# A change to a kernel

A Trainium2 kernel in Tile. Each change is traced through the code before it is run; then its result is given, and at the end why.

## The inputs

From the reference program:

~~~python
kernel_name = 'mk_hybrid_d1_jaxref_r4_5c62de'
~~~

The reference program's inputs, by name, type and shape:

~~~text
L0_attn_a_x: float32 [4, 512, 512]
L0_attn_a_gamma: float32 [512]
L0_attn_a_beta: float32 [512]
L0_attn_a_W1: float32 [128, 512]
L0_attn_a_b1: float32 [128]
L0_attn_a_W2: float32 [64, 128]
L0_attn_a_b2: float32 [64]
L0_attn_a_W3: float32 [1, 64]
L0_attn_a_b3: float32 [1]
L0_attn_a_Wqkv: float32 [192, 512]
L0_attn_a_bqkv: float32 [192]
L0_attn_a_Wout: float32 [512, 64]
L0_attn_a_bout: float32 [512]
L0_attn_b_W_attn: float32 [512, 1536]
L0_attn_b_W_proj: float32 [512, 512]
L0_attn_b_lambda_q1: float32 [512]
L0_attn_b_lambda_k1: float32 [512]
L0_attn_b_lambda_q2: float32 [512]
L0_attn_b_lambda_k2: float32 [512]
L0_ffn_w_gate_up: float32 [4096, 512]
L0_ffn_w_down: float32 [512, 2048]
~~~

## The kernel

This version passes the check below. Parts that the changes do not touch are left out, as marked.

~~~python
import heapq
from contextlib import ExitStack
import numpy as np
import concourse.bass as bass
import concourse.tile as tile
from concourse import mybir
from concourse._compat import with_exitstack
from concourse.masks import make_identity
F32 = mybir.dt.float32
F16 = mybir.dt.float16
I32 = mybir.dt.int32
U32 = mybir.dt.uint32
AF = mybir.ActivationFunctionType
ALU = mybir.AluOpType
AX = mybir.AxisListType
PSUM = bass.MemoryType.PSUM
DRAM = bass.MemoryType.DRAM
B, S, D = 4, 512, 512
NT = S // 128
KK = D // 128
INTER = 2048
NC = INTER // 128
TOPK = 51
ROUNDS = (TOPK + 7) // 8
GROUPS = (13, 13, 13, 12)
PAUSE = 1.0
EPS = 1e-5
R_BUFS = 8
LEAD = 6
SX = 2.0 ** 10
PK_G, PK_B, PK_B1, PK_B2, PK_W3, PK_B3, PK_M1, PK_M2, PK_N = 0, 4, 8, 9, 10, 11, 12, 13, 14
def _size(dt):
    return 2 if dt == F16 else 4
class Plan:
    STICK = 8.0
    DRAIN = 0.1
    PERIOD = 3.41333
    LAG = {"PE": 0.2, "ACT": 0.135, "DVE": 0.12, "POOL": 0.06, "SP": 0.1}
    class Engine:
        def __init__(self, plan, key, eng):
            self.plan, self.key, self.eng = plan, key, eng
        def __getattr__(self, op):
            return lambda *a, **k: self.plan.add(self.key, self.eng, op, a, k)
    def __init__(self, nc):
        self.tasks, self.tiles, self.tags = [], {}, {}
        self.behind = ((), 0.0)
        self.pause = {}
        E = mybir.EngineType
        self.kinds = {"PE": E.PE, "ACT": E.Activation, "DVE": E.DVE, "POOL": E.Pool, "SP": E.SP}
        engs = (("PE", nc.tensor), ("ACT", nc.scalar), ("DVE", nc.vector), ("POOL", nc.gpsimd), ("SP", nc.sync))
        self.engines = [self.Engine(self, k, e) for k, e in engs]
    @staticmethod
    def free(ap):
        n = 1
        for d in list(ap.shape)[1:]:
            n *= d
        return n
    def cost(self, key, op, a, k):
        free = self.free
        if key == "PE":
            n, m = free(a[0]), free(a[1])
            f32 = a[1].dtype == F32
            if op == "transpose":
                return n / 1200 + 0.0025, 128, 0
            w = 32 if m <= 32 else 64 if m <= 64 else 128
            t = (n / 1200 + 0.0027) * 2 if f32 else n / 2400 + 0.0027
            if w < 128:
                t += 0.024 if f32 else 0.012
            return t, w, (a[0].start_partition() or 0) // w if w < 128 else 0
        if key == "SP":
            return 0.48, 0, 0
        aps = [x for x in a if hasattr(x, "tensor")]
        n = max(free(x) for x in aps)
        ptrs = sum(free(x) == 1 for x in list(a[1:]) + list(k.values()) if hasattr(x, "tensor"))
        psum = any(x.space == PSUM for x in aps)
        if key == "ACT":
            if op == "copy":
                t = 0.04 if psum else 0.08 + (0.29 if n > 600 else 0)
            elif "accum_out" in k:
# ... lines 80 to 83 left out
        elif key == "DVE":
            fast = op in ("tensor_scalar", "tensor_copy") and not psum
            if op == "reciprocal":
                t = 0.055 + n * 0.0064
# ... lines 88 to 104 left out
    def span(ap):
        item = _size(ap.dtype)
        dims = list(ap.ap)
        lo = ap.offset
        if ap.space == DRAM:
            return 0, 1, lo * item, (lo + sum(s * (n - 1) for s, n in dims) + 1) * item
        p0 = ap.start_partition()
        lo -= p0 * dims[0][0] if lo >= dims[0][0] and dims[0][0] else 0
        return p0, p0 + ap.shape[0], lo * item, (lo + sum(s * (n - 1) for s, n in dims[1:]) + 1) * item
    def add(self, key, eng, op, a, k):
        i = len(self.tasks)
        deps, tiles = set(), []
        outs = [a[0]] + ([k["accum_out"]] if "accum_out" in k else [])
        ins = [x for x in list(a[1:]) + [v for n, v in k.items() if n != "accum_out"]]
        ins = [x.ap if isinstance(x, bass.IndirectOffsetOnAxis) else x for x in ins]
        for write, group in ((False, ins), (True, outs)):
            for x in group:
                if not hasattr(x, "tensor"):
                    continue
                name = x.tensor.name
                t = self.tiles.get(name)
                if t is None:
                    tag = getattr(x.tensor, "cap_key", None)
                    if tag is not None:
                        bufs = x.tensor.bufs or x.tensor.tag_meta.bufs
                        self.tags.setdefault(tag, [bufs, []])[1].append(name)
                    t = self.tiles[name] = {"tag": tag, "hist": [], "tasks": set()}
                tiles.append(name)
                r = self.span(x)
                keep = []
                for h in t["hist"]:
                    (p0, p1, b0, b1), j, w = h
                    hit = p0 < r[1] and r[0] < p1 and b0 < r[3] and r[2] < b1
                    if hit and (w or write):
                        if j != i:
                            deps.add(j)
                        if write and r[0] <= p0 and p1 <= r[1] and r[2] <= b0 and b1 <= r[3]:
                            continue
                    keep.append(h)
                keep.append((r, i, write))
                t["hist"] = keep
                t["tasks"].add(i)
        for j in self.behind[0]:
            deps.add(j)
            self.pause[j, i] = self.behind[1]
        self.behind = ((), 0.0)
        cost, width, col = self.cost(key, op, a, k)
        self.tasks.append((key, eng, op, a, k, deps, set(tiles), cost, width, col))
    def run(self, rank, edges, pre, tags, back=False, stick=0.0):
        tasks = self.tasks
        n = len(tasks)
        tags = {k: (b, list(reversed(t))) for k, (b, t) in tags.items()}
        left = {m: len(t["tasks"]) for m, t in self.tiles.items()}
        tagged = {m: t["tag"] for m, t in self.tiles.items()}
        waits = [pre[i] + sum(tagged[m] is not None for m in t[6]) for i, t in enumerate(tasks)]
        ready = [0.0] * n
        start = [0.0] * n
# ... lines 162 to 173 left out
        P = self.PERIOD
        def settle(i, t):
            if t > ready[i]:
                ready[i] = t
            waits[i] -= 1
            if not waits[i]:
                heapq.heappush(soon[tasks[i][0]], (ready[i], i))
        def place(tag, t):
            if tags[tag][1]:
                for j in self.tiles[tags[tag][1].pop()]["tasks"]:
                    settle(j, t)
        for tag, (bufs, _) in tags.items():
# ... lines 186 to 241 left out
    def issue(self, tc, rounds=5):
        tasks = self.tasks
        n = len(tasks)
        after, before = [[] for _ in range(n)], [[] for _ in range(n)]
        npre, nsuc = [0] * n, [0] * n
        self.xfer = [0.0] * n
        for i, t in enumerate(tasks):
            if t[2] == "dma_start":
                self.xfer[i] = self.free(t[3][0]) * t[3][0].shape[0] * _size(t[3][0].dtype) / 300e3
        for j, t in enumerate(tasks):
            for i in t[5]:
                k, kj = tasks[i][0], t[0]
                lag = 0.0 if k == kj == "PE" else self.LAG[k] + (0.05 if kj in ("PE", "POOL") else 0.0)
                if tasks[i][2] == "indirect_dma_start":
                    lag = 1.5
                lag = self.pause.get((i, j), lag)
                after[i].append((j, lag))
                before[j].append((i, lag + (1.6 + self.xfer[i] if self.xfer[i] else 0.0)))
                npre[j] += 1
                nsuc[i] += 1
        rank, t = [], 0.0
        for task in tasks:
            rank.append(t)
            if task[0] == "PE":
                t += task[7] * task[8] / 128
        best = None
        for r in range(rounds + 1):
            key = {m: min(rank[i] for i in t["tasks"]) for m, t in self.tiles.items()}
            tags = {k: (b, sorted(ms, key=key.get) if r else ms) for k, (b, ms) in self.tags.items()}
            order, start, length = self.run(rank, after, npre, tags, stick=self.STICK)
            if best is None or length < best[0]:
                best = (length, order)
            if r == rounds:
                break
            end = [start[i] + tasks[i][7] for i in range(n)]
            key = {m: max(end[i] for i in t["tasks"]) for m, t in self.tiles.items()}
            tags = {k: (b, sorted(ms, key=key.get, reverse=True)) for k, (b, ms) in self.tags.items()}
            _, bs, _ = self.run([-e for e in end], before, nsuc, tags, True)
            rank = [-(bs[i] + tasks[i][7]) for i in range(n)]
        order = best[1]
        with tc.manual_schedule(engines=set(self.kinds.values())):
            for i in order:
                _, eng, op, a, k = tasks[i][:5]
                getattr(eng, op)(*a, **k)
@with_exitstack
def hybrid_block(ctx: ExitStack, tc: tile.TileContext, I, out):
    nc = tc.nc
    plan = Plan(nc)
    T, A, V, P, SP = plan.engines
    ps = ctx.enter_context(tc.tile_pool(name="ps", bufs=3, space=PSUM))
    dram = ctx.enter_context(tc.tile_pool(name="dram", bufs=1, space=DRAM))
    cpool = ctx.enter_context(tc.tile_pool(name="const", bufs=1))
    pp = ctx.enter_context(tc.tile_pool(name="pairs", bufs=2))
    fp = ctx.enter_context(tc.tile_pool(name="ffn", bufs=2))
    def const(name, shape, dt=F32, pool=None):
        return (pool or cpool).tile(shape, dt, name=name, tag=name)
    def zt(name):
        return ps.tile([128, 512], F32, name=name, tag="z", bufs=7)
    def pzt(name):
        return ps.tile([128, 512], F32, name=name, tag="z", bufs=7)
    def simt(name):
        return ps.tile([128, 512], F32, name=name, tag="sim", bufs=1)
    def acct(name):
        return ps.tile([128, 512], F32, name=name, tag="z", bufs=7)
    def wtmp(name):
        return fp.tile([128, 512], F32, name=name, tag="pt", bufs=5)
    def mm(o, l, r, st, sp):
        T.matmul(o, l, r, start=st, stop=sp)
    ident = const("ident", [128, 128])
# ... lines 311 to 324 left out
    xa_d = [dram.tile([128, NT, D], F32, name=f"xa{b}", tag=f"xa{b}") for b in range(B)]
    kv_d = [dram.tile([S, 128], F32, name=f"kv{b}", tag=f"kv{b}") for b in range(B)]
    wf_d = [dram.tile([128, 2, 1536], F16, name=f"wf{c}", tag=f"wf{c}") for c in range(NC)]
    wx_d = [dram.tile([128, 2, 2, 512], F16, name=f"wx{c}", tag=f"wx{c}") for c in range(8)]
# ... lines 329 to 331 left out
    s_gu, s_d, s_a, s_p, s_w = (sc[:, i : i + 1] for i in range(5))
    c_tanh, c_down, c_exp, c_proj, c_kv, w_up, w_dn, c_nexp = (sc[:, i : i + 1] for i in range(5, 13))
    w2s = const("w2s", [128, 2, 64], F16)
    def top(dst, src, n):
        w = fp.tile([128, 4, 128], F32, name="diag", tag="ft", bufs=2)
        z = zt("top")
        for i in range(n):
            V.tensor_scalar(w[:, i, :], ident, src[:, i : i + 1], None, ALU.mult)
        mm(z[:, 0 : n * 128], ones, w[:, 0:n, :], True, True)
        V.tensor_reduce(dst, z[:, 0 : n * 128].rearrange("p (a n) -> p a n", n=128), AX.X, ALU.max)
    def pow2(dst, src, n):
        top(dst, src, n)
        d = dst.bitcast(I32)
        V.tensor_scalar(dst, dst, 1e-36, None, ALU.max)
        V.tensor_scalar(d, d, 0x7F800000, 1, ALU.bitwise_and, ALU.logical_shift_right)
        V.tensor_scalar(d, d, 127 << 22, None, ALU.add)
        V.tensor_scalar(d, d, 0x7F800000, None, ALU.bitwise_and)
    def rsqrt(y, x, u):
        yi = y.bitcast(I32)
        V.tensor_scalar(yi, x.bitcast(I32), 1, None, ALU.logical_shift_right)
        V.tensor_scalar(yi, yi, -1, 0x5F3759DF, ALU.mult, ALU.add)
        for _ in range(4):
            V.tensor_tensor(u, y, y, ALU.mult)
            V.scalar_tensor_tensor(u, u, -0.5, x, ALU.mult, ALU.mult)
            V.scalar_tensor_tensor(y, u, 1.5, y, ALU.add, ALU.mult)
    def prep_w2():
        b1 = pk[:, PK_B1 : PK_B1 + 1]
        V.scalar_tensor_tensor(ab1, b1, -1.0, b1, ALU.mult, ALU.max)
        j2 = fp.tile([128, 64], F32, name="j2", tag="ft", bufs=2)
        n1 = const("n1", [128, 1], pool=fp)
        A.activation(j2, w2t, AF.Square, accum_out=n1)
        pow2(pw[:, 4:5], n1, 1)
        V.reciprocal(ipw[:, 4:5], pw[:, 4:5])
        V.tensor_scalar(s_w, ipw[:, 4:5], 2.0 ** 12, None, ALU.mult)
        V.tensor_scalar(w_up, ipw[:, 4:5], 2.0 ** 26, None, ALU.mult)
        V.tensor_scalar(w_dn, pw[:, 4:5], 2.0 ** -26, None, ALU.mult)
        wn = fp.tile([128, 64], F32, name="w2n", tag="ft", bufs=2)
        V.tensor_scalar(wn, w2t, s_w, -1.0, ALU.mult, ALU.mult)
        V.tensor_copy(w2s[:, 0, :], wn)
        V.tensor_tensor(w2s[:, 1, :], wn, w2s[:, 0, :], ALU.subtract)
    def prep_scales():
        n2 = const("n2", [128, 68], pool=fp)
        loads = [I["wgu"][t * 128 : (t + 1) * 128] for t in range(32)]
# ... lines 375 to 383 left out
        nm = const("nm4", [128, 4], pool=fp)
# ... lines 385 to 396 left out
    def prep_lambda():
        yield 0
        dt_ = fp.tile([128, 2], F32, name="ldot", tag="ldot", bufs=1)
# ... lines 400 to 406 left out
        ev = fp.tile([128, 2], F32, name="lexp", tag="lexp", bufs=1)
        P.tensor_tensor(ev, ebase, dt_, ALU.pow)
        lm = fp.tile([128, 4], F32, name="lmv", tag="lmv", bufs=1)
# ... lines 410 to 422 left out
    def split(name, hi, lo, src, s):
        w = fp.tile([128, 512], F32, name=name, tag="pt", bufs=5)
        SP.dma_start(w, src)
        A.activation(hi, w, AF.Copy, scale=s)
        V.scalar_tensor_tensor(lo, w, s, hi, ALU.mult, ALU.subtract)
    def layernorm(name, src, dst, tiles):
        n, t0 = len(tiles), tiles[0]
        st = fp.tile([128, n, 6], F32, name=name + "st", tag="lnst", bufs=2)
        mv = fp.tile([128, n, 2], F32, name=name + "mv", tag="lnmv", bufs=2)
        rs = fp.tile([128, 4, n], F32, name=name + "rs", tag="lnrs", bufs=2)
        for i, t in enumerate(tiles):
            V.bn_stats(st[:, i, :], src[:, t, :])
        for i in range(n):
            V.bn_aggr(mv[:, i, :], st[:, i, :])
        V.tensor_scalar(rs[:, 0, :], mv[:, :, 1], EPS, SX ** -2.0, ALU.add, ALU.mult)
        rsqrt(rs[:, 1, :], rs[:, 0, :], rs[:, 3, :])
        V.scalar_tensor_tensor(rs[:, 2, :], mv[:, :, 0], -1.0, rs[:, 1, :], ALU.mult, ALU.mult)
        for i, t in enumerate(tiles):
            A.activation(dst[:, t, :], src[:, t, :], AF.Identity, scale=rs[:, 1, i : i + 1], bias=rs[:, 2, i : i + 1])
    st_a = {}
    def phase_a(b):
# ... lines 444 to 456 left out
        st = fp.tile([128, NT, 6], F32, name=f"ln0_{b}st", tag="lnst", bufs=2)
        mv = fp.tile([128, NT, 2], F32, name=f"ln0_{b}mv", tag="lnmv", bufs=2)
        rs = fp.tile([128, 8, NT], F32, name=f"ln0_{b}rs", tag="lnrs", bufs=2)
        n = 2 if b == 0 else NT
        for t0 in range(0, NT, n):
# ... lines 462 to 484 left out
        for k in range(KK):
# ... lines 486 to 488 left out
            gk, bk = pk[:, PK_G + k : PK_G + k + 1], pk[:, PK_B + k : PK_B + k + 1]
            if b == 0 and k % 2:
                V.tensor_scalar(xn[:, k, :], tp, gk, bk, ALU.mult, ALU.add)
            else:
                A.activation(xn[:, k, :], tp, AF.Identity, scale=gk, bias=bk)
            yield 1
        hp = zt(f"hp{b}")
        for k in range(KK):
            mm(hp, w1t[:, k, :], xn[:, k, :], k == 0, k == KK - 1)
        m1 = pp.tile([128, 8], F32, name=f"hm{b}", tag="hm", bufs=3)
        V.tensor_reduce(m1[:, 0:1], hp, AX.X, ALU.max, apply_absolute_value=True)
        V.tensor_tensor(m1[:, 0:1], m1[:, 0:1], ab1, ALU.add)
        top(m1[:, 1:2], m1[:, 0:1], 1)
# ... lines 502 to 507 left out
        V.tensor_scalar(m1[:, 6:7], m1[:, 3:4], pk[:, PK_B1 : PK_B1 + 1], None, ALU.mult)
        tr = bigt(f"ht{b}")
        tr, hc = tr[:, 0:2], tr[:, 2:4]
        A.activation(hc[:, 0, :], hp, AF.Copy, scale=m1[:, 3:4])
        A.activation(hc[:, 1, :], hp, AF.Identity, scale=m1[:, 3:4], bias=m1[:, 6:7])
        V.tensor_scalar(tr.bitcast(I32), hc.bitcast(I32), -8192, None, ALU.bitwise_and)
        hw = pp.tile([128, 2, S], F32, name=f"hw{b}", tag="hw", bufs=2)
        hv = hw.bitcast(F16).rearrange("p a (n t) -> p a n t", t=2)
        A.copy(hv[:, :, :, 1], tr)
        V.tensor_tensor(hv[:, :, :, 0], hc, tr, ALU.subtract)
        yield 4
        zp = zt(f"zp{b}")
        av = hw[:, 1, :].bitcast(F16).rearrange("p (g s k t) -> p g s k t", s=2, k=16, t=2)
        for n, (w, t) in enumerate(((0, 0), (1, 1), (0, 1))):
            for s in range(2):
                mm(zp[64 * s : 64 * s + 64, 0:256], w2s[:, w, :], av[:, :, s, :, t], n == 0, n == 2)
        zb = pp.tile([128, 256], F32, name=f"zb{b}", tag="zb", bufs=2)
        V.tensor_scalar(zb, zp[:, 0:256], -1.0, m1[:, 4:5], ALU.mult, ALU.add)
        w3 = pp.tile([128, 47], F32, name=f"w3{b}", tag="w3", bufs=3)
# ... lines 527 to 529 left out
        q = pp.tile([128, NT, 64], F32, name=f"q{b}", tag="q", bufs=3)
        kv = fp.tile([128, NT, 128], F32, name=f"kvs{b}", tag="pt", bufs=5)
        for t in range(NT):
            qp = zt(f"qp{b}_{t}")
            for k in range(KK):
                mm(qp[:, 0:192], xn[:, k, t * 128 : (t + 1) * 128], wqkv[:, k, :], k == 0, k == KK - 1)
            V.tensor_tensor(q[:, t, :], qp[:, 0:64], bqkv[:, 0:64], ALU.add)
            V.tensor_tensor(kv[:, t, :], qp[:, 64:192], bqkv[:, 64:192], ALU.add)
            yield 1
        SP.dma_start(kv_d[b].rearrange("(t p) e -> p t e", p=128), kv)
        st_a[b] = (hw, zb, w3, q)
    sims = {}
    row = [0]
    gathered = []
    topks = []
    def pair_group(b, it, k, g):
        hw, zb, _, _ = st_a[b]
        i1 = it * 128 + g * 32 + k
        m = pp.tile([128, 2, S], F32, name=f"m{b}_{i1}", tag="m", bufs=4)
        z = acct(f"z{b}_{i1}") if b == 0 and g % 2 else pzt(f"z{b}_{i1}")
        r = pp.tile([128, S], F32, name=f"r{b}_{i1}", tag="r", bufs=R_BUFS)
        V.tensor_scalar(m[:, 0, :], hw[:, 0, :], hw[:, 1, i1 : i1 + 1], None, ALU.min)
        V.tensor_scalar(m[:, 1, :], hw[:, 0, :], hw[:, 1, i1 + 16 : i1 + 17], None, ALU.min)
        mv = m.bitcast(F16).rearrange("p a (n t) -> p a n t", t=2)
        for n, (w, t) in enumerate(((0, 0), (1, 1), (0, 1))):
            for s in range(2):
                mm(z[64 * s : 64 * s + 64, :], w2s[:, w, :], mv[:, s, :, t], n == 0, n == 2)
        c = it * 64 + g * 16 + k
        A.activation(r, z, AF.Relu, bias=zb[:, c : c + 1])
        return r
    sims_open = {}
    def pair_sums(b, it, k, rr):
        w3 = st_a[b][2]
        if k == 0:
            sims_open[0] = simt(f"sim{b}_{it}")
        sim = sims_open[0]
        for g in range(4):
            mm(sim[32 * g : 32 * g + 32, :], w3[:, 15 - k : 47 - k], rr[g], k == 0, k == 15)
        if k < 15:
            return
        s = pp.tile([128, S], F32, name=f"sims{b}_{it}", tag="sims", bufs=2)
        A.activation(s, sim, AF.Identity, bias=pk[:, PK_B3 : PK_B3 + 1])
        dg = s[:, it * 128 : (it + 1) * 128]
        P.affine_select(dg, dg, [[-1, 128]], ALU.not_equal, 0.0, base=0, channel_multiplier=1)
        sims[b, it] = s
        topks.append([topk_tile(b, it), row[0], b])
    aos = {}
    def topk_tile(b, it):
        s = sims.pop((b, it))
        ix = pp.tile([128, 8 * ROUNDS], U32, name=f"ix{b}_{it}", tag="ix")
        idx = pp.tile([128, 4 * ROUNDS], U32, name=f"idx{b}_{it}", tag="idx", bufs=1)
        vm = pp.tile([128, 8 * ROUNDS], F32, name=f"vm{b}_{it}", tag="vm")
        q = st_a[b][3][:, it, :]
        sc_ = pp.tile([128, TOPK, 32], F32, name=f"sc{b}_{it}", tag="sc", bufs=1)
        gs = []
        for r in range(ROUNDS):
            sl = slice(8 * r, 8 * r + 8)
            V.max(vm[:, sl], s)
            plan.behind = (tuple(gathered), PAUSE)
            V.max_index(ix[:, sl], vm[:, sl], s)
            if r + 1 < ROUNDS:
                V.match_replace(s, vm[:, sl], s, -3.0e38)
            done = 0
            for part in range(2):
                cols = range(8 * r + 4 * part, min(8 * r + 4 * part + 4, TOPK))
                if not cols:
                    continue
                if part:
                    plan.behind = (tuple(gathered), PAUSE)
                    V.tensor_copy(idx[:, 4 * r : 4 * r + 4], ix[:, cols[0] : cols[0] + 4])
                for col in cols:
                    if not gs or j == GROUPS[len(gs) - 1]:
                        g, j = pp.tile([128, 13, 128], F32, name=f"g{b}_{it}_{len(gs)}", tag="g", bufs=5), 0
                        gs.append((g, col, GROUPS[len(gs)]))
                    at = idx[:, col - 4 * r - 4 : col - 4 * r - 3] if part else ix[:, col : col + 1]
                    P.indirect_dma_start(g[:, j, :], None, kv_d[b], bass.IndirectOffsetOnAxis(ap=at, axis=0))
                    j += 1
                    done += j == GROUPS[len(gs) - 1]
                gathered[:] = range(len(plan.tasks) - len(cols), len(plan.tasks))
            yield 2
            if done:
                w, lo, n = gs[-1 if j == GROUPS[len(gs) - 1] else -2]
                V.tensor_tensor(w[:, :n, 0:64], w[:, :n, 0:64], q.unsqueeze(1).to_broadcast([128, n, 64]), ALU.mult)
                V.tensor_tensor(sc_[:, lo : lo + n, :], w[:, :n, 0:32], w[:, :n, 32:64], ALU.add)
        mx = pp.tile([128, 2, 32], F32, name=f"mx{b}_{it}", tag="mx")
        c = float(1.0 / np.sqrt(2.0))
        def over(dst, scr, parts, op):
            cur, n = parts[0], parts[0].shape[1]
            for p in parts[1:]:
                k = p.shape[1]
                V.tensor_tensor(scr[:, 0:k], cur[:, 0:k], p, op)
                cur = scr
            while n > 2:
                k = n // 2
                V.tensor_tensor(scr[:, 0:k], scr[:, 0:k], scr[:, n - k : n], op)
                n -= k
            V.tensor_tensor(dst, scr[:, 0], scr[:, 1], op)
        scr = gs[0][0][:, :, 0:32]
        parts = [sc_[:, lo : lo + n, :] for _, lo, n in gs]
        over(mx[:, 0, :], scr, parts, ALU.max)
        V.tensor_tensor(sc_, sc_, mx[:, 0, :].unsqueeze(1).to_broadcast([128, TOPK, 32]), ALU.subtract)
        A.activation(sc_, sc_, AF.Exp, scale=c)
        over(mx[:, 1, :], scr, parts, ALU.add)
        yield 8
# ... lines 634 to 641 left out
        ao = pp.tile([128, 64], F32, name=f"ao{b}_{it}", tag="ao", bufs=8)
        pvs = [g[:, :n, 64:128] for g, _, n in gs]
        over(ao, pvs[0], pvs, ALU.add)
        V.tensor_tensor(
            ao.rearrange("p (d h) -> p d h", d=2), ao.rearrange("p (d h) -> p d h", d=2),
            mx[:, 1, :].unsqueeze(1).to_broadcast([128, 2, 32]), ALU.mult)
        aos[b, it] = ao
    def bigt(name, shape=(128, NT, D), dt=F32):
        return fp.tile(list(shape), dt, name=name, tag="big", bufs=5)
    def out_a(b):
        X = fp.tile([128, NT, D], F32, name=f"X{b}", tag="X", bufs=2)
        SP.dma_start(X, xa_d[b])
        for it in range(NT):
            tp = zt(f"aop{b}_{it}")
            T.transpose(tp[0:64, 0:128], aos.pop((b, it)), ident)
            at = fp.tile([65, 128], F32, name=f"at{b}_{it}", tag="hl", bufs=2)
            P.memset(at[64:65, :], 1.0)
            A.copy(at[0:64, :], tp[0:64, 0:128])
            yield 0.4
            op = zt(f"op{b}_{it}")
            mm(op, at, wout, True, True)
            V.tensor_tensor(X[:, it, :], op, X[:, it, :], ALU.add)
            yield 0.9
        return X
    def normed_t(name, X, zt=zt):
        xh = bigt(name + "xh")
        xt = bigt(name + "xt", (128, 2, KK, S), F16)
        for hf in range(2):
            tiles = range(2 * hf, 2 * hf + 2)
            layernorm(f"{name}{hf}", X, xh, tiles)
            yield 5
            for t in tiles:
                tp = zt(f"{name}t{t}")
                for k in range(KK):
                    T.transpose(tp[:, k * 128 : (k + 1) * 128], xh[:, t, k * 128 : (k + 1) * 128], ident)
                tv = tp.rearrange("p (k n) -> p k n", k=KK)
                cs = slice(t * 128, (t + 1) * 128)
                A.copy(xt[:, 0, :, cs], tv)
                V.tensor_tensor(xt[:, 1, :, cs], tv, xt[:, 0, :, cs], ALU.subtract)
                yield 0.5
        return xt
    PARTS = ((0, 0), (0, 1), (1, 0))
    def ffn(name, X, first=False):
        xt = yield from normed_t(name, X)
        H = S // 2
        def down(acc, h, w, c):
            for n, (i, j) in enumerate(PARTS):
                for t in range(2):
                    mm(acc[t], h[:, i, t * 128 : (t + 1) * 128], w[:, j, :], c == 0 and n == 0, c == NC - 1 and n == 2)
                yield 0.43
        def load_wd(nm, c):
            w = fp.tile([128, 2, 512], F16, name=f"{name}{nm}{c}", tag="wd", bufs=3)
            SP.dma_start(w, wf_d[c][:, :, 1024:1536])
            return w
        def add(acc, t0):
            for t in range(2):
                V.scalar_tensor_tensor(X[:, t0 + t, :], acc[t], c_down, X[:, t0 + t, :], ALU.mult, ALU.add)
        hk = fp.tile([128, NC, 2, H], F16, name=f"{name}hk", tag="hk", bufs=1)
        acc = [acct(f"{name}a{t}") for t in range(2)]
        for c in range(NC):
            w = fp.tile([128, 2, 2, KK, 128], F16, name=f"{name}w{c}", tag="wgu", bufs=2)
            wr = w.rearrange("p h g k m -> p h (g k m)")
            if first:
                wd = fp.tile([128, 2, 512], F16, name=f"{name}wd{c}", tag="wd", bufs=3)
                for q in range(3):
                    cs = slice(q * 512, q * 512 + 512)
                    o = wd if q == 2 else wr[:, :, cs]
                    split(f"{name}wr{c}_{q}", o[:, 0], o[:, 1], I["wf"][c, :, cs], s_d if q == 2 else s_gu)
                SP.dma_start(wf_d[c][:, :, 0:1024], wr)
                SP.dma_start(wf_d[c][:, :, 1024:1536], wd)
            else:
                SP.dma_start(wr, wf_d[c][:, :, 0:1024])
                wd = load_wd("wd", c)
            gu = []
            for g in range(2):
                z = zt(f"{name}z{c}_{g}")
                n = 0
                for (i, j) in PARTS:
                    for k in range(KK):
                        mm(z, w[:, i, g, k, :], xt[:, j, k, :], n == 0, n == 11)
                        n += 1
                    yield 0.86
                gu.append(z)
            t = fp.tile([128, S], F32, name=f"{name}t{c}", tag="ft", bufs=2)
            A.activation(t, gu[0], AF.Tanh, scale=c_tanh)
            V.scalar_tensor_tensor(t, t, 1.0, gu[0], ALU.add, ALU.mult)
            V.scalar_tensor_tensor(t, gu[1], 2.0 ** -35, t, ALU.mult, ALU.mult)
            ha = fp.tile([128, 2, H], F16, name=f"{name}h{c}", tag="fh", bufs=3)
            for h, ts_ in ((ha, slice(0, H)), (hk[:, c], slice(H, S))):
                A.copy(h[:, 0, :], t[:, ts_])
                V.tensor_tensor(h[:, 1, :], t[:, ts_], h[:, 0, :], ALU.subtract)
            if c:
                yield from down(acc, *last)
            last = (ha, wd, c)
        yield from down(acc, *last)
        add(acc, 0)
        acc = [acct(f"{name}b{t}") for t in range(2)]
        for c in range(NC):
            yield from down(acc, hk[:, c], load_wd("we", c), c)
        add(acc, 2)
    def serial(*gens):
        for g in gens:
            yield from g()
    def attn_b(name, X, first=False, late=False):
        z_ = pzt if late else zt
        s_cost = 0.8 if late else 1.2
        PT, ppool, ptag = (R_BUFS, pp, "r") if late else (5, fp, "pt")
        xt = yield from normed_t(name, X, z_)
        def load_wx(w, c, s):
            if first:
                for j in range(2):
                    split(f"{name}wr{c}_{j}", w[:, 0, j], w[:, 1, j], I["wx"][:, 2 * c + j, :], s)
                SP.dma_start(wx_d[c], w)
            else:
                SP.dma_start(w, wx_d[c])
        qk_d = []
        for g in range(4):
            w = fp.tile([128, 2, 2, KK, 128], F16, name=f"{name}wq{g}", tag="wgu", bufs=2)
            load_wx(w.rearrange("p h j k m -> p h j (k m)"), g, s_a)
            qk_d.append(dram.tile([2, 2, 128, S], F16, name=f"{name}qkd{g}", tag="qkd", bufs=8))
            for a in range(2):
                z = z_(f"{name}qk{g}_{a}")
                n = 0
                for (i, j) in PARTS:
                    for k in range(KK):
                        mm(z, w[:, i, a, k, :], xt[:, j, k, :], n == 0, n == 11)
                        n += 1
                hl = fp.tile([128, 2, S], F16, name=f"{name}hl{g}_{a}", tag="hl", bufs=2)
                cs = 2.0 ** -13 if a == 0 else c_kv
                A.activation(hl[:, 0, :], z, AF.Copy, scale=cs)
                V.scalar_tensor_tensor(hl[:, 1, :], z, cs, hl[:, 0, :], ALU.mult, ALU.subtract)
                SP.dma_start(qk_d[g][a].rearrange("h p n -> p h n"), hl)
                yield 2.6
        def load2(nm, c, s):
            w = bigt(name + nm, (128, 2, 2, 2, 512), F16)
            for kp in range(2):
                load_wx(w[:, kp], c + kp, s)
            return w
        def rows(z, l, w, t):
            n = 0
            for (i, j) in PARTS:
                for k in range(KK):
                    mm(z, l[:, i, k, t * 128 : (t + 1) * 128], w[:, k // 2, j, k % 2, :], n == 0, n == 11)
                    n += 1
        v = bigt(name + "v", (128, NT, D))
        ws = load2("wv", 4, s_a)
        for t in range(NT):
            z = z_(f"{name}v{t}")
            rows(z, xt, ws, t)
            A.copy(v[:, t, :], z)
            yield 2.6
        def stack(g):
            if late:
                qs = pp.tile([98, 4, S], F16, name=f"{name}qs{g}", tag="m", bufs=4)
                ks = pp.tile([98, 4, S], F16, name=f"{name}ks{g}", tag="g", bufs=5)
            else:
                qks = bigt(f"{name}qks{g}", (98, 2, 4, S), F16)
                qs, ks = qks[:, 0], qks[:, 1]
            for dst, a, order in ((qs, 0, (0, 0, 1)), (ks, 1, (0, 1, 0))):
                for r, part in enumerate(order):
                    SP.dma_start(dst[32 * r : 32 * r + 32], qk_d[g][a, part].rearrange("(h r) n -> r h n", h=4))
            P.memset(ks[96:98], 2.0 ** 11)
            nm = fp.tile([128, 3, 4, 4], F32, name=f"{name}nm{g}", tag="nm", bufs=2)
            for h in range(4):
                for t in range(NT):
                    z = z_(f"{name}s{g}_{h}_{t}")
                    mm(z, qs[0:96, h, t * 128 : (t + 1) * 128], ks[0:96, h, :], True, True)
                    V.tensor_reduce(nm[:, 0, h, t : t + 1], z, AX.X, ALU.max)
                    if True:
                        V.tensor_scalar(nm[:, 2, h, t : t + 1], nm[:, 0, h, t : t + 1], c_nexp, None, ALU.mult)
                        A.activation(z, z, AF.Exp, scale=c_exp, bias=nm[:, 2, h, t : t + 1], accum_out=nm[:, 1, h, t : t + 1])
                    yield s_cost
            yield 1.5
            n = 32
            ms = fp.tile([128, 2 * n], F32, name=f"{name}ms{g}", tag="ms", bufs=2)
            mh = fp.tile([128, n], F16, name=f"{name}mh{g}", tag="mh", bufs=2)
            nf = nm.rearrange("p a h t -> p (a h t)")
            V.tensor_scalar(nf[:, 0:16], nf[:, 0:16], -(2.0 ** -11), None, ALU.mult)
            V.tensor_scalar(nf[:, 16:32], nf[:, 16:32], 2.0 ** -9, None, ALU.mult)
            V.reciprocal(nf[:, 16:32], nf[:, 16:32])
            V.tensor_copy(mh, nf[:, 0:n])
            V.tensor_copy(ms[:, 0:n], mh)
            V.tensor_tensor(ms[:, n : 2 * n], nf[:, 0:n], mh, ALU.subtract)
            zm = z_(f"{name}mt{g}")
            T.transpose(zm[0 : 2 * n, 0:128], ms, ident)
            mr = fp.tile([2 * n, 128], F16, name=f"{name}mr{g}", tag="mr", bufs=2)
            A.copy(mr, zm[0 : 2 * n, 0:128])
            for part in range(2):
                SP.dma_start(qs[96 + part : 97 + part].rearrange("o h (t n) -> o (h t) n", n=128), mr[n * part : n * part + 16, :])
            stacks.append((qs, ks, mr))
        stacks = []
        pre = serial(*(lambda g=g: stack(g) for g in range(4)))
        for _ in range(4 * LEAD):
            yield next(pre)
        at = bigt(name + "ao", (128, 2, KK, S), F16)
        def products(o, st, pt, l):
            for h in range(4):
                mm(o[32 * h : 32 * h + 32, :], l(h), pt[h], st == 0, st == NT - 1)
            return 0.85
        def finish(st, pt, av, g):
            yield products(av, st, pt, lambda h: v[:, st, (4 * g + h) * 32 : (4 * g + h + 1) * 32])
        for g in range(4):
            qs, ks, mr = stacks[g]
            av = (simt if late else acct)(f"{name}av{g}")
            last = None
            for st in range(NT):
                pt = [ppool.tile([128, S], F32, name=f"{name}pt{g}_{st}_{h}", tag=ptag, bufs=PT) for h in range(4)]
                for h in range(4):
                    z = z_(f"{name}st{g}_{st}_{h}")
                    mm(z, ks[:, h, st * 128 : (st + 1) * 128], qs[:, h, :], True, True)
                    A.activation(pt[h], z, AF.Exp, scale=c_exp)
                    yield s_cost
                    yield next(pre, 0)
                    if last and h == PT - 5:
                        yield from finish(*last)
                last = (st, pt, av, g)
            yield from finish(*last)
            rl = fp.tile([128, S], F32, name=f"{name}rl{g}", tag="ft", bufs=2)
            z = z_(f"{name}rb{g}")
            for t in range(NT):
                mm(z[:, t * 128 : (t + 1) * 128], sel[:, t, :], mr, True, True)
            A.activation(rl, z, AF.Copy, scale=2.0 ** -19)
            V.tensor_tensor(rl, av, rl, ALU.mult)
            A.copy(at[:, 0, g, :], rl)
            V.tensor_tensor(at[:, 1, g, :], rl, at[:, 0, g, :], ALU.subtract)
            yield 0
        ws = load2("wp", 6, s_p)
        for t in range(NT):
            z = z_(f"{name}p{t}")
            rows(z, at, ws, t)
            V.scalar_tensor_tensor(X[:, t, :], z, c_proj, X[:, t, :], ALU.mult, ALU.add)
            yield 2.6
    def weave(*parts):
        at = [p[2] for p in parts]
        live = set(range(len(parts)))
        while live:
            i = min(live, key=lambda j: (at[j], j))
            c = next(parts[i][0], None)
            if c is None:
                live.discard(i)
            else:
                at[i] += c / parts[i][1]
                yield c
    def emit(gen):
        for _ in gen:
            pass
    def step_topks(flush=-1):
        for t in list(topks):
            while t[2] <= flush or t[1] <= row[0]:
                c = next(t[0], None)
                if c is None:
                    topks.remove(t)
                    break
                t[1] += c
    def pairs(b):
        last = None
        for it in range(NT):
            for k in range(16):
                row[0] += 1
                step_topks()
                rr = []
                for g in range(4):
                    rr.append(pair_group(b, it, k, g))
                    yield 0.65
                    if g == 0 and last:
                        pair_sums(*last)
                        yield 0.86
                last = (b, it, k, rr)
        pair_sums(*last)
        yield 0.86
        if b == B - 1:
            step_topks(b)
    def store(b):
        SP.dma_start(out[b].rearrange("(t p) d -> p t d", p=128), X.pop(b))
    X = {}
    def start(b):
        step_topks(b)
        X[b] = yield from out_a(b)
    def f1(b, **kw):
        return lambda: ffn(f"f{b}", X[b], **kw)
    def at(b, **kw):
        return lambda: attn_b(f"b{b}", X[b], **kw)
    def f2(b):
        def g():
            yield from ffn(f"e{b}", X[b])
            store(b)
        return g
    prep_w2()
    emit(phase_a(0))
    emit(weave((pairs(0), 1, 0), (serial(lambda: phase_a(1), prep_scales, prep_lambda), 0.3, 0)))
    main = serial(lambda: pairs(1), lambda: pairs(2), lambda: pairs(3))
    side = serial(
        lambda: start(0),
        lambda: weave((f1(0, first=True)(), 1, 0), (phase_a(2), 0.2, 20)),
        at(0, first=True),
        lambda: weave((f2(0)(), 1, 0), (phase_a(3), 0.2, 20)),
        lambda: start(1), f1(1), at(1), f2(1), lambda: start(2), f1(2))
    emit(weave((main, 1, 0), (side, 1.8, 100)))
    emit(start(3))
    emit(weave((at(2, late=True)(), 1, 0), (f1(3)(), 1, 20)))
    emit(weave((serial(at(3, late=True), f2(3)), 1, 0), (f2(2)(), 1, 20)))
    plan.issue(tc)
def _layouts(v):
    f = {k[3:]: np.ascontiguousarray(np.asarray(a)) for k, a in v.items()}
    perm = np.array([2 * h + d for d in range(2) for h in range(32)])
    wqkv = f["attn_a_Wqkv"].reshape(3, 64, D)[:, perm].reshape(192, D)
    bqkv = f["attn_a_bqkv"].reshape(3, 64)[:, perm].reshape(1, 192)
    kt = lambda w: w.T.reshape(KK, 128, -1).transpose(1, 0, 2)
    m1 = np.tile(np.repeat(np.array([1.0, 0.0], np.float32), 16), 4)[:, None]
    pk = np.concatenate(
        [f["attn_a_gamma"].reshape(KK, 128).T, f["attn_a_beta"].reshape(KK, 128).T, f["attn_a_b1"][:, None],
         np.tile(f["attn_a_b2"], 2)[:, None], np.tile(f["attn_a_W3"][0], 2)[:, None],
         np.broadcast_to(f["attn_a_b3"], (128, 1)), m1, 1.0 - m1], axis=1)
    wa = np.concatenate([kt(f["attn_a_W1"]).reshape(128, -1), kt(wqkv).reshape(128, -1), np.broadcast_to(bqkv, (128, 192))], axis=1)
    sel = np.zeros((2, 32, NT, 4, 32), np.float16)
    for h in range(4):
        for t in range(NT):
            sel[:, 16 + 4 * h + t, t, h] = 1.0
    sel = sel.reshape(64, NT, 128)
    wgu, wdn = f["ffn_w_gate_up"], f["ffn_w_down"]
    g = wgu.reshape(2, NC, 128, KK, 128).transpose(1, 4, 0, 3, 2).reshape(NC, 128, 1024)
    d = wdn.T.reshape(NC, 128, D)
    wat, wpr = f["attn_b_W_attn"], f["attn_b_W_proj"]
    c = np.arange(256).reshape(4, 4, 16)
    cols = []
    for t in range(4):
        for o in (0, 256):
            cols.append(np.concatenate([np.concatenate([c[t, h] + o, c[t, h] + o + 512]) for h in range(4)]))
    wx = [wat[:, i].reshape(KK, 128, 128).transpose(1, 0, 2).reshape(128, 512) for i in cols]
    wx += [wat[k * 128 : (k + 1) * 128, 1024:] for k in range(KK)]
    wx += [wpr[k * 128 : (k + 1) * 128] for k in range(KK)]
    lam = np.concatenate([f["attn_b_lambda_" + n] for n in ("q1", "q2", "k1", "k2")])[None]
    r = {
        "x": f["attn_a_x"], "pk": pk, "wa": wa, "sel": sel,
        "wout": np.concatenate([f["attn_a_Wout"][:, perm].T, f["attn_a_bout"][None]]), "w2t": f["attn_a_W2"].T,
        "wgu": wgu, "wdn": wdn, "wat": wat.T, "wpr": wpr, "wf": np.concatenate([g, d], axis=2),
        "wx": np.stack(wx, axis=1), "lam": lam,
    }
    return {k: np.ascontiguousarray(a) for k, a in r.items()}
def kernel(**inputs):
    import concourse.bacc as bacc
    from concourse.bass_utils import run_bass_kernel_spmd
    arrays = _layouts(inputs)
    nc = bacc.Bacc("TRN2", target_bir_lowering=False, num_devices=1)
    I = {k: nc.dram_tensor(k, a.shape, mybir.dt.from_np(a.dtype), kind="ExternalInput").ap() for k, a in arrays.items()}
    out = nc.dram_tensor("out", (B, S, D), F32, kind="ExternalOutput").ap()
    with tile.TileContext(nc, schedule_with_timeline_sim=True) as tc:
        hybrid_block(tc, I, out)
    r = run_bass_kernel_spmd(nc, [arrays], core_ids=[0])
    return r.results[0]["out"]
~~~

## The check

Each version is built for the chip and then run in the instruction-level simulator with its race detector on. The run must end, and the outputs must be finite and agree with the reference within bounds. A version can fail by a data race, a semaphore race, a deadlock, NaN or inf, wrong values, a read of memory that it has not written, or a refusal by the build. The simulator fills memory that was never written with NaN and refuses most reads of bytes that still belong to an earlier tile. Tile gives a tile its slot at its first write; tiles of one tag take their slots in the order in which the code first writes them, while other ready work may be reordered; a deadlock over slots is found when the kernel is built.

## Change 1, to the kernel above

~~~diff
--- before.py
+++ after.py
@@ -25,7 +25,7 @@
 GROUPS = (13, 13, 13, 12)
 PAUSE = 1.0
 EPS = 1e-5
-R_BUFS = 8
+R_BUFS = 12
 LEAD = 6
 SX = 2.0 ** 10
 PK_G, PK_B, PK_B1, PK_B2, PK_W3, PK_B3, PK_M1, PK_M2, PK_N = 0, 4, 8, 9, 10, 11, 12, 13, 14
@@ -545,7 +545,7 @@
     def pair_group(b, it, k, g):
         hw, zb, _, _ = st_a[b]
         i1 = it * 128 + g * 32 + k
-        m = pp.tile([128, 2, S], F32, name=f"m{b}_{i1}", tag="m", bufs=4)
+        m = pp.tile([128, 2, S], F32, name=f"m{b}_{i1}", tag="m", bufs=6)
         z = acct(f"z{b}_{i1}") if b == 0 and g % 2 else pzt(f"z{b}_{i1}")
         r = pp.tile([128, S], F32, name=f"r{b}_{i1}", tag="r", bufs=R_BUFS)
         V.tensor_scalar(m[:, 0, :], hw[:, 0, :], hw[:, 1, i1 : i1 + 1], None, ALU.min)
@@ -572,7 +572,7 @@
         dg = s[:, it * 128 : (it + 1) * 128]
         P.affine_select(dg, dg, [[-1, 128]], ALU.not_equal, 0.0, base=0, channel_multiplier=1)
         sims[b, it] = s
-        topks.append([topk_tile(b, it), row[0], b])
+        topks.append([topk_tile(b, it), row[0], b * NT + it])
     aos = {}
     def topk_tile(b, it):
         s = sims.pop((b, it))
@@ -648,10 +648,8 @@
         aos[b, it] = ao
     def bigt(name, shape=(128, NT, D), dt=F32):
         return fp.tile(list(shape), dt, name=name, tag="big", bufs=5)
-    def out_a(b):
-        X = fp.tile([128, NT, D], F32, name=f"X{b}", tag="X", bufs=2)
-        SP.dma_start(X, xa_d[b])
-        for it in range(NT):
+    def out_a(b, X, tiles):
+        for it in tiles:
             tp = zt(f"aop{b}_{it}")
             T.transpose(tp[0:64, 0:128], aos.pop((b, it)), ident)
             at = fp.tile([65, 128], F32, name=f"at{b}_{it}", tag="hl", bufs=2)
@@ -662,83 +660,80 @@
             mm(op, at, wout, True, True)
             V.tensor_tensor(X[:, it, :], op, X[:, it, :], ALU.add)
             yield 0.9
-        return X
+    def normed_half(name, X, xh, xt, hf, zt=zt):
+        tiles = range(2 * hf, 2 * hf + 2)
+        layernorm(f"{name}{hf}", X, xh, tiles)
+        yield 5
+        for t in tiles:
+            tp = zt(f"{name}t{t}")
+            for k in range(KK):
+                T.transpose(tp[:, k * 128 : (k + 1) * 128], xh[:, t, k * 128 : (k + 1) * 128], ident)
+            tv = tp.rearrange("p (k n) -> p k n", k=KK)
+            cs = slice(t * 128, (t + 1) * 128)
+            A.copy(xt[:, 0, :, cs], tv)
+            V.tensor_tensor(xt[:, 1, :, cs], tv, xt[:, 0, :, cs], ALU.subtract)
+            yield 0.5
     def normed_t(name, X, zt=zt):
         xh = bigt(name + "xh")
         xt = bigt(name + "xt", (128, 2, KK, S), F16)
         for hf in range(2):
-            tiles = range(2 * hf, 2 * hf + 2)
-            layernorm(f"{name}{hf}", X, xh, tiles)
-            yield 5
-            for t in tiles:
-                tp = zt(f"{name}t{t}")
-                for k in range(KK):
-                    T.transpose(tp[:, k * 128 : (k + 1) * 128], xh[:, t, k * 128 : (k + 1) * 128], ident)
-                tv = tp.rearrange("p (k n) -> p k n", k=KK)
-                cs = slice(t * 128, (t + 1) * 128)
-                A.copy(xt[:, 0, :, cs], tv)
-                V.tensor_tensor(xt[:, 1, :, cs], tv, xt[:, 0, :, cs], ALU.subtract)
-                yield 0.5
+            yield from normed_half(name, X, xh, xt, hf, zt)
         return xt
     PARTS = ((0, 0), (0, 1), (1, 0))
-    def ffn(name, X, first=False):
-        xt = yield from normed_t(name, X)
+    def ffn(name, X, first=False, ahead=lambda hf: ()):
         H = S // 2
+        xh = bigt(name + "xh")
+        xt = bigt(name + "xt", (128, 2, KK, S), F16)
         def down(acc, h, w, c):
             for n, (i, j) in enumerate(PARTS):
                 for t in range(2):
                     mm(acc[t], h[:, i, t * 128 : (t + 1) * 128], w[:, j, :], c == 0 and n == 0, c == NC - 1 and n == 2)
                 yield 0.43
-        def load_wd(nm, c):
-            w = fp.tile([128, 2, 512], F16, name=f"{name}{nm}{c}", tag="wd", bufs=3)
-            SP.dma_start(w, wf_d[c][:, :, 1024:1536])
-            return w
-        def add(acc, t0):
+        for hf in range(2):
+            yield from ahead(hf)
+            yield from normed_half(name, X, xh, xt, hf)
+            ts_ = slice(hf * H, hf * H + H)
+            acc = [acct(f"{name}a{hf}_{t}") for t in range(2)]
+            for c in range(NC):
+                id_ = f"{hf}_{c}"
+                w = fp.tile([128, 2, 2, KK, 128], F16, name=f"{name}w{id_}", tag="wgu", bufs=2)
+                wr = w.rearrange("p h g k m -> p h (g k m)")
+                wd = fp.tile([128, 2, 512], F16, name=f"{name}wd{id_}", tag="wd", bufs=3)
+                if first and hf == 0:
+                    for q in range(3):
+                        cs = slice(q * 512, q * 512 + 512)
+                        o = wd if q == 2 else wr[:, :, cs]
+                        split(f"{name}wr{c}_{q}", o[:, 0], o[:, 1], I["wf"][c, :, cs], s_d if q == 2 else s_gu)
+                    SP.dma_start(wf_d[c][:, :, 0:1024], wr)
+                    SP.dma_start(wf_d[c][:, :, 1024:1536], wd)
+                else:
+                    SP.dma_start(wr, wf_d[c][:, :, 0:1024])
+                    SP.dma_start(wd, wf_d[c][:, :, 1024:1536])
+                z = zt(f"{name}z{id_}")
+                for g in range(2):
+                    if g:
+                        plan.behind = ((gate_end,), 0.0)
+                    n = 0
+                    for (i, j) in PARTS:
+                        for k in range(KK):
+                            mm(z[:, g * H : g * H + H], w[:, i, g, k, :], xt[:, j, k, ts_], n == 0, n == 11)
+                            n += 1
+                        gate_end = len(plan.tasks) - 1
+                        yield 0.43
+                gate, up = z[:, 0:H], z[:, H : 2 * H]
+                t = fp.tile([128, H], F32, name=f"{name}t{id_}", tag="ft", bufs=2)
+                A.activation(t, gate, AF.Tanh, scale=c_tanh)
+                V.scalar_tensor_tensor(t, t, 1.0, gate, ALU.add, ALU.mult)
+                V.scalar_tensor_tensor(t, up, 2.0 ** -35, t, ALU.mult, ALU.mult)
+                h = fp.tile([128, 2, H], F16, name=f"{name}h{id_}", tag="fh", bufs=3)
+                A.copy(h[:, 0, :], t)
+                V.tensor_tensor(h[:, 1, :], t, h[:, 0, :], ALU.subtract)
+                if c:
+                    yield from down(acc, *last)
+                last = (h, wd, c)
+            yield from down(acc, *last)
             for t in range(2):
-                V.scalar_tensor_tensor(X[:, t0 + t, :], acc[t], c_down, X[:, t0 + t, :], ALU.mult, ALU.add)
-        hk = fp.tile([128, NC, 2, H], F16, name=f"{name}hk", tag="hk", bufs=1)
-        acc = [acct(f"{name}a{t}") for t in range(2)]
-        for c in range(NC):
-            w = fp.tile([128, 2, 2, KK, 128], F16, name=f"{name}w{c}", tag="wgu", bufs=2)
-            wr = w.rearrange("p h g k m -> p h (g k m)")
-            if first:
-                wd = fp.tile([128, 2, 512], F16, name=f"{name}wd{c}", tag="wd", bufs=3)
-                for q in range(3):
-                    cs = slice(q * 512, q * 512 + 512)
-                    o = wd if q == 2 else wr[:, :, cs]
-                    split(f"{name}wr{c}_{q}", o[:, 0], o[:, 1], I["wf"][c, :, cs], s_d if q == 2 else s_gu)
-                SP.dma_start(wf_d[c][:, :, 0:1024], wr)
-                SP.dma_start(wf_d[c][:, :, 1024:1536], wd)
-            else:
-                SP.dma_start(wr, wf_d[c][:, :, 0:1024])
-                wd = load_wd("wd", c)
-            gu = []
-            for g in range(2):
-                z = zt(f"{name}z{c}_{g}")
-                n = 0
-                for (i, j) in PARTS:
-                    for k in range(KK):
-                        mm(z, w[:, i, g, k, :], xt[:, j, k, :], n == 0, n == 11)
-                        n += 1
-                    yield 0.86
-                gu.append(z)
-            t = fp.tile([128, S], F32, name=f"{name}t{c}", tag="ft", bufs=2)
-            A.activation(t, gu[0], AF.Tanh, scale=c_tanh)
-            V.scalar_tensor_tensor(t, t, 1.0, gu[0], ALU.add, ALU.mult)
-            V.scalar_tensor_tensor(t, gu[1], 2.0 ** -35, t, ALU.mult, ALU.mult)
-            ha = fp.tile([128, 2, H], F16, name=f"{name}h{c}", tag="fh", bufs=3)
-            for h, ts_ in ((ha, slice(0, H)), (hk[:, c], slice(H, S))):
-                A.copy(h[:, 0, :], t[:, ts_])
-                V.tensor_tensor(h[:, 1, :], t[:, ts_], h[:, 0, :], ALU.subtract)
-            if c:
-                yield from down(acc, *last)
-            last = (ha, wd, c)
-        yield from down(acc, *last)
-        add(acc, 0)
-        acc = [acct(f"{name}b{t}") for t in range(2)]
-        for c in range(NC):
-            yield from down(acc, hk[:, c], load_wd("we", c), c)
-        add(acc, 2)
+                V.scalar_tensor_tensor(X[:, 2 * hf + t, :], acc[t], c_down, X[:, 2 * hf + t, :], ALU.mult, ALU.add)
     def serial(*gens):
         for g in gens:
             yield from g()
@@ -792,7 +787,7 @@
             yield 2.6
         def stack(g):
             if late:
-                qs = pp.tile([98, 4, S], F16, name=f"{name}qs{g}", tag="m", bufs=4)
+                qs = pp.tile([98, 4, S], F16, name=f"{name}qs{g}", tag="m", bufs=6)
                 ks = pp.tile([98, 4, S], F16, name=f"{name}ks{g}", tag="g", bufs=5)
             else:
                 qks = bigt(f"{name}qks{g}", (98, 2, 4, S), F16)
@@ -893,9 +888,9 @@
                     topks.remove(t)
                     break
                 t[1] += c
-    def pairs(b):
+    def pairs(b, tiles=range(NT)):
         last = None
-        for it in range(NT):
+        for it in tiles:
             for k in range(16):
                 row[0] += 1
                 step_topks()
@@ -910,15 +905,19 @@
         pair_sums(*last)
         yield 0.86
         if b == B - 1:
-            step_topks(b)
+            step_topks(b * NT + NT - 1)
     def store(b):
         SP.dma_start(out[b].rearrange("(t p) d -> p t d", p=128), X.pop(b))
     X = {}
     def start(b):
-        step_topks(b)
-        X[b] = yield from out_a(b)
+        yield 0
+        X[b] = fp.tile([128, NT, D], F32, name=f"X{b}", tag="X", bufs=2)
+        SP.dma_start(X[b], xa_d[b])
     def f1(b, **kw):
-        return lambda: ffn(f"f{b}", X[b], **kw)
+        def ahead(hf):
+            step_topks(b * NT + 2 * hf + 1)
+            yield from out_a(b, X[b], range(2 * hf, 2 * hf + 2))
+        return serial(lambda: start(b), lambda: ffn(f"f{b}", X[b], ahead=ahead, **kw))
     def at(b, **kw):
         return lambda: attn_b(f"b{b}", X[b], **kw)
     def f2(b):
@@ -928,17 +927,15 @@
         return g
     prep_w2()
     emit(phase_a(0))
-    emit(weave((pairs(0), 1, 0), (serial(lambda: phase_a(1), prep_scales, prep_lambda), 0.3, 0)))
-    main = serial(lambda: pairs(1), lambda: pairs(2), lambda: pairs(3))
+    emit(weave((pairs(0, range(0, 2)), 1, 0), (serial(prep_scales, prep_lambda), 0.5, 0)))
+    main = serial(lambda: weave((pairs(0, range(2, 4)), 1, 0), (phase_a(1), 0.3, 0)), lambda: pairs(1), lambda: pairs(2), lambda: pairs(3))
     side = serial(
-        lambda: start(0),
-        lambda: weave((f1(0, first=True)(), 1, 0), (phase_a(2), 0.2, 20)),
+        lambda: weave((f1(0, first=True), 1, 0), (phase_a(2), 0.2, 60)),
         at(0, first=True),
         lambda: weave((f2(0)(), 1, 0), (phase_a(3), 0.2, 20)),
-        lambda: start(1), f1(1), at(1), f2(1), lambda: start(2), f1(2))
-    emit(weave((main, 1, 0), (side, 1.8, 100)))
-    emit(start(3))
-    emit(weave((at(2, late=True)(), 1, 0), (f1(3)(), 1, 20)))
+        lambda: f1(1), at(1), f2(1), lambda: f1(2))
+    emit(weave((main, 1, 0), (side, 1.6, 150)))
+    emit(weave((at(2, late=True)(), 1, 0), (f1(3), 1, 20)))
     emit(weave((serial(at(3, late=True), f2(3)), 1, 0), (f2(2)(), 1, 20)))
     plan.issue(tc)
 def _layouts(v):
~~~

### Trace

1. The hunks, in order.
- `R_BUFS` 8 to 12: tag "r" in `pairs`, and also `PT` in the late branch of `attn_b`.
- Tag "m" 4 to 6, in `pair_group` and in the late `qs`.
- `topks` entries carry `b * NT + it` instead of `b`.
- `out_a` takes X and a tile range; `normed_half` is split out of `normed_t`.
- `ffn` runs both halves as full passes over c; the "hk" tile goes; gate and up share one PSUM bank `z`; a `plan.behind` edge is added.
- `pairs` takes tiles; the last flush becomes `step_topks(b * NT + NT - 1)`.
- `start` only loads X; `f1` becomes a generator with `ahead`; the weaves at the end change.

2. Space. Does SBUF grow? Tag "r" gains 4 x 2048 = 8192 bytes per partition. Tag "m" holds 2 x 512 x 4 = 4096 bytes a tile, so it gains 8192. "hk" was 16 x 2 x 256 x 2 = 16384 bytes and is gone. The new `t` is [128, 256] in "ft", still sized by the 2048-byte `rl`. The net is zero, so the sum is no larger than before.

3. Flush indices. `f1(0)` with hf=0 calls `step_topks(1)`, whose limit covers tiles (0,0) and (0,1). `emit(weave((pairs(0, range(0, 2)), ...` has run to its end, including the trailing `pair_sums(*last)`, so both were put in `topks` and `aos` gets them. For hf=1 the limit is 3, which needs `pairs(0, range(2, 4))`. One tile costs 16 x (4 x 0.65 + 0.86), about 55, so two cost about 110, plus `phase_a(1)` at rate 0.3, at most about 33 meanwhile. The side starts at 150 and reaches hf=1 only after about 16 x 9 x 0.43, or 62, divided by 1.6. Those entries therefore exist. For b=3, `step_topks(15)` at the end of `pairs(3)` drains everything before `f1(3)`.

4. Generators. `weave` calls `next(parts[i][0], None)`; `f1(...)` now returns `serial(...)`, a generator, so dropping the `()` is consistent. Inside `serial`, `lambda: f1(1)` gives a generator when called. `X[b]` is looked up inside `lambda: ffn(f"f{b}", X[b], ...)`, after `start(b)` has set it. X has two slots: X3 follows X1, whose last reader is `store(1)` in `f2(1)`, emitted before `f1(2)` ends. `phase_a` is partly left out; its place in the emission precedes each `pairs(b)` by the estimate: side f1(0) ends near main 246 against pairs(2) near 344.

5. Gate and up in one bank. Each is 256 fp32 columns of one 2 KiB bank. The first up matmul has start=True. The Trainium skill's PSUM page says such a matmul clears the written bits of the whole bank on the quadrants it writes, so an interleaved gate matmul would overwrite its partial sum. Can up begin early? `gate_end = len(plan.tasks) - 1` is last set after the 12th gate matmul, and `plan.behind = ((gate_end,), 0.0)` comes immediately before the first up matmul, with no yield between them. `add` puts that index into its `deps`. The other 11 up matmuls depend on it through the history. Gate data survive, because only bits are cleared. Tanh reading the gate columns while PE writes the up columns is a same-bank pair on two engines, which the tile framework serialises within a tensor.

6. The halves of `ffn`. For hf=0, first=True, c=0..15 the split weights are stored to `wf_d[c]`. For hf=1 they are loaded from there, and the history makes each load depend on the store. `h` carries exactly 256 tokens, and `down` slices t=0,1 of it. X rows `2 * hf + t` match `normed_half` tiles 2hf and 2hf+1. `acc` starts at c=0, n=0, one bank for each t. The wgu and wd tags keep their counts. Nothing fails here.

7. The other use of `R_BUFS`. In `attn_b`: `PT, ppool, ptag = (R_BUFS, pp, "r") if late else (5, fp, "pt")`. Later: `for h in range(4)` with `if last and h == PT - 5: yield from finish(*last)`. Does that test still fire?
- Not late: PT = 5, so h == 0 fires at st = 1, 2, 3 for the previous st.
- Late before the change: PT = 8, so h == 3.
- Late now: PT = 12, so h == 7, and h only takes 0, 1, 2, 3. It never fires.

8. Running the late loop by hand, g = 0. At st=0, `last` is None; four exps fill pt tiles; last = (0, ...). At st=1 no `finish` runs and `last` is overwritten by (1, ...). The same holds at st=2 and st=3. After the loop `yield from finish(*last)` runs once, for st=3. The products of st 0, 1 and 2 are never emitted, so three quarters of the weighted sum over keys is absent. The diff does not touch this test.

9. What the one call writes. `mm(o[32 * h : ...], l(h), pt[h], st == 0, st == NT - 1)` with st=3 has start False. So `av`, a `simt` tile in the single "sim" bank, never gets a start matmul. By the Trainium skill's PSUM page a matmul without the first flag adds where the written bit is set. The earlier occupant was a `sim` tile whose four quadrant groups set bits on all 512 columns, so the old contents are added: similarity sums for the first g, the previous av afterwards. Those are finite numbers.

10. Consequence. `V.tensor_tensor(rl, av, rl, ALU.mult)` takes this av into `at`, then projection adds it into X[2] and X[3], for all four g. Output rows of batches 2 and 3 are wrong on every schedule. Does it hang? Each unread pt tile has only its exp as accessor, so its slot is freed after that. No wait depends on the missing products.

11. Weighing. The certain fault is the dead `h == PT - 5` test in both late attentions. The matmul accumulating onto an earlier tile's bank could also be refused as a stale read, if the accumulate counts as one. Following the written bits, it yields finite sums, and the missing three key blocks spoil the result in any case. Wrong values is the forecast, with the stale accumulate second.

Verdict before the run: it gives wrong values (chance of passing: 3 in 100).

### Result

The version read memory that it had not written, or went out of bounds.

~~~text
RuntimeError: Attempt to read data for psum tensor b2av0_5244 (id: 1689) accessed memory that's potentially conflicting with
  - sim3_3_4601 (line 303, id: 1497)
~~~

## Trying a fix

Steps 7 to 9 found it. The read is made by an accumulating matmul: `b2av0`, from `simt` in the late `attn_b`, has no start write, so its one "sim" slot still holds `sim3_3`. The `finish` test must fire within h 0 to 3 whatever `PT` is.

~~~diff
--- before.py
+++ after.py
@@ -848,5 +848,5 @@
                     yield s_cost
                     yield next(pre, 0)
-                    if last and h == PT - 5:
+                    if last and h == min(PT - 5, 3):
                         yield from finish(*last)
                 last = (st, pt, av, g)
~~~

With `PT` 12 the test fires at h == 3, and with 5 still at h == 0. All four key blocks are then summed, and st 0 starts each `av`. Two blocks hold eight "r" tiles, within twelve. The restored matmuls alter the planned order, and the halved `ffn` keeps `xh` and `xt` in "big" beside late attention, at about five slots of five. A slot deadlock or a later fault remains possible, but seems unlikely. Chance of passing: 85 in 100.

The patched version passed the check.

The pass confirms that the missing `finish` calls caused the refusal: with them emitted the outputs agree with the reference and the slots suffice; the patched version was not run on a chip. The patch cures the fault and gives up no part of the change: both tags keep their twelve and six slots. A literal 3 for the late branch would do as well. No hunk was tested alone.

## Why change 1 failed

What decides is the PSUM page's rule, with the check's refusal of bytes that belong to an earlier tile: a matmul without start adds where the written bit is set, and so reads what the bank holds. Before the change `PT` was 8, so `PT - 5` was 3, a value that h takes. A chip would be harmed: by that rule it would add stale sums, and by the code the first three key blocks are missing from batches 2 and 3 (not run).

The trace in hindsight. Steps 7 to 9 reached the cause, and the pass of the patched version bears them out. Step 11 went wrong in ranking. It noted that the accumulate "could also be refused as a stale read", then placed wrong values first, assuming that the checker would let finite sums through. The check's text says that the simulator "refuses most reads of bytes that still belong to an earlier tile". An accumulate onto set bits reads those bytes, and `simt` has `bufs=1`, so `b2av0` took the one slot that the `sim` tiles of `pairs` had filled before it. That refusal comes during the run, before any output is compared.

Step 9's account of the later groups, adding the previous `av`, describes a point that the run did not reach. Step 2's "The net is zero" stands: "r" and "m" gain what "hk" frees, and the new `h` and `t` tiles do not raise their tags' maximum.

To carry over. When a buffer count changes, search for every other use of the constant, especially an equality against a loop index. If the lost work includes the matmul with start set, and the slot held an earlier tile whose written bits are still set there, expect the stale-read refusal before any comparison of values.
